# A change to a kernel

A Trainium2 kernel in raw Bass. Each change is traced through the code before it is run; then its result is given, and at the end why.

## The inputs

The reference program's inputs, by name, type and shape:

~~~text
x: float32 [8, 64, 2048]
ctx_4096: float32 [8, 1601, 2048]
L0_attn_w_q: float32 [2048, 4096]
L0_attn_w_k: float32 [2048, 1024]
L0_attn_w_v: float32 [2048, 1024]
L0_attn_w_o: float32 [4096, 2048]
L0_ffn_A_w: float32 [512, 2048]
L0_ffn_B_w: float32 [2048, 512]
L0_ffn_Wq_w: float32 [16, 2048]
L0_ffn_keys: float32 [64, 16]
~~~

## The kernel

This version passes the check below. Parts that the changes do not touch are left out, as marked.

~~~python
import concourse.bass as bass
from concourse import mybir
from contextlib import ExitStack
from dataclasses import dataclass
F32 = mybir.dt.float32
F32R = mybir.dt.float32r
I32 = mybir.dt.int32
ALU = mybir.AluOpType
ACT = mybir.ActivationFunctionType
AX = mybir.AxisListType
P = 128
B, LQ, D = 8, 64, 2048
LK = 1601
DC = D // P
# ... lines 15 to 24 left out
HALVES = 2
TILES = [[128] * 6 + [65], [128] * 6]
KEY0 = [0, sum(TILES[0])]
KEYS = [sum(t) for t in TILES]
# ... lines 29 to 34 left out
CHUNKS, UNITS = 4, 2
PER = DC // CHUNKS
STEPS = STAGES * PER
# ... lines 38 to 57 left out
def product_steps():
    at, step_of = {}, {}
    for h in range(STAGES):
        n = USES_OF[h % HALVES]
        for i in range(n):
            t = PER * (h + 1) + PV_AT + (i * PER // n if h < STAGES - 1 else i // JOINT)
# ... lines 64 to 73 left out
Q_AT = 2 * PER - 1
def side_transposes():
    at = {}
    for h in range(STAGES):
        t = PER * (h + 1) + PV_AT
# ... lines 79 to 82 left out
    for b in range(1, B):
        for u in range(CHUNKS):
            at[HALVES * PER * (b - 1) + Q_AT, u] = [("q", b, 4 * u + k) for k in range(4)]
# ... lines 86 to 108 left out
def kernel_program(nc, x, ctx, w_q, w_k, w_v, w_o, a_w, b_w, wq_w, keys, out):
# ... lines 110 to 112 left out
    with stack:
        row_bn = stack.enter_context(nc.sbuf_tensor("row_bn", [P, RT, NCOL, 6], F32))
        ps = stack.enter_context(nc.psum_tensor("ps", [P, 8, 512], F32))
# ... lines 116 to 160 left out
def cross_attention(nc, stack, x_rows, ctx, x1, x1_norm, ps, ident, ident_ready, x1_tiles, x1_ahead, row_bn,
# ... lines 162 to 178 left out
    xq = sb("xa_xq", [P, D])[0:LQ, :]
    ct = sb("xa_ct", [P, CHUNKS, KEYS[0] + 1])
    q_t = sb("xa_q_t", [P, 2, DC, LQ])
    e_t = sb("xa_e_t", [P, HALVES, JOINT, SIDES * LQ])
    e_odd = sb("xa_e_odd", [P, LQ])
    xr = sb("xa_xr", [LQ, D])
    acc = sb("xa_acc", [P, D])
    low = sb("xa_low", [LQ, 2, 512])
    expo = sb("xa_expo", [P, MAIN])
    odd_half = sb("xa_odd_half", [LQ, ODD])
    odd_s = sb("xa_odd_s", [LQ, ODD])
    odd_e = sb("xa_odd_e", [LQ, ODD])
    mx = sb("xa_mx", [P, HALVES])
    mx_low = sb("xa_mx_low", [LQ, HALVES])
    mx_odd = sb("xa_mx_odd", [LQ, 1])
    run_max = sb("xa_run_max", [LQ, HALVES])
    neg_max = sb("xa_neg_max", [P, HALVES])
    row_sum = sb("xa_row_sum", [P, HALVES])
    sum_low = sb("xa_sum_low", [LQ, HALVES])
    sum_odd = sb("xa_sum_odd", [LQ, 1])
    sums = sb("xa_sums", [LQ, HALVES])
    alpha = sb("xa_alpha", [P, 1])
    total = sb("xa_total", [LQ, 2])
    bn = sb("xa_bn", [LQ, NCOL, 6])
    mv = sb("xa_mv", [LQ, 2])
    rs_w = sb("xa_rs_w", [LQ, 4])
    out_bn = sb("xa_out_bn", [LQ, NCOL, 6])
    out_mv = sb("xa_out_mv", [LQ, 2])
    out_rs = sb("xa_out_rs", [LQ, 5])
    assert here[0] <= small_end
    ps_t = ps[:, 0:4, :].rearrange("p (u b) n -> p u (b n)", u=UNITS)
    ps_s = ps[:, 4:6, :]
    ps_q = ps[:, 4:6, :].rearrange("p b n -> p (b n)")
    pool_ready = sem("xa_pool_ready")
    raw_in = [[sem(f"xa_raw_in{x}{c}") for c in range(NCOL)] for x in range(HALVES)]
    xq_in = sem("xa_xq_in")
    xr_in = sem("xa_xr_in")
    q_ready = sem("xa_q_ready")
    t_done = sem("xa_t_done")
    first_copied = sem("xa_first_copied")
    second_copied = sem("xa_second_copied")
    first_q_done = sem("xa_first_q_done")
    first_q_out = sem("xa_first_q_out")
    s_done = [sem(f"xa_s_done{a}") for a in range(SIDES)]
    pv_done = [sem(f"xa_pv_done{a}") for a in range(SIDES)]
    odd_copied = sem("xa_odd_copied")
    max_done = sem("xa_max_done")
    max_low = sem("xa_max_low")
    neg_ready = sem("xa_neg_ready")
    stats_ready = sem("xa_stats_ready")
    e_ready = sem("xa_e_ready")
    alpha_ready = sem("xa_alpha_ready")
    sums_ready = sem("xa_sums_ready")
    first_out = sem("xa_first_out")
    rescaled = sem("xa_rescaled")
    low_ready = sem("xa_low_ready")
    folded = sem("xa_folded")
    first_low = sem("xa_first_low")
    rest_ready = sem("xa_rest_ready")
    finished = sem("xa_finished")
    stored = [sem(f"xa_stored{c}") for c in range(NCOL)]
    out_stats = sem("xa_out_stats")
    out_norm = sem("xa_out_norm")
    norm_stored = sem("xa_norm_stored")
    ahead_in = [sem(f"xa_ahead_in{r}") for r in range(RT - 1)]
    sixth_in = sem("xa_sixth_in")
    chain = sem("xa_chain")
    def column(c):
        return slice(c * 512, (c + 1) * 512)
    def side(a):
        return slice(a * LQ, (a + 1) * LQ)
    def group_bank(h, c):
        return ps[:, (6 if h < STAGES - 1 or c < 2 else 4) + c % 2, :]
    def both(eng, sems, n):
        for s in sems:
            eng.wait_ge(s, n)
    def group_over(h, c):
        return uses_before(h) + GROUP_END[h % HALVES][c] + 1
    def width(t):
        return KEYS[t // PER % HALVES] if t < STEPS else 0
    def side_parts(t, u):
        at = width(t)
        for what, n, k in SIDE.get((t, u), []):
            w = SIDES * LQ if what == "e" else LQ
            part = ps_t[:, u % UNITS, at:at + w]
            if what == "e":
                yield e_t[:, n % HALVES, k, :], part
            elif what == "odd":
                yield e_odd[0:ODD, :], part[0:ODD, :]
            else:
                yield q_t[:, n % 2, k, :], part
            at += w
    def side_copies(t, u):
        parts = list(side_parts(t, u))
        if parts and SIDE[t, u][0][0] == "q":
            what, b, k = SIDE[t, u][0]
            at = width(t)
            yield (q_t[:, b % 2, k:k + 4, :], ps_t[:, u % UNITS, at:at + 4 * LQ].rearrange("p (c q) -> p c q", q=LQ))
        else:
            yield from parts
    def cross_sync(sp, aside):
        def load_piece(b, x, c):
            for k0, k1, p0, p in loads[x]:
                sp.dma_start(raw[x][p0:p0 + p, c, k0:k1, :], keys_of(b, x, c, k0, k1, p0, p)).then_inc(raw_in[x][c], 16)
        def load_rows(b, dst, s):
            sp.dma_start(dst[:], x_rows[b * LQ:(b + 1) * LQ, :]).then_inc(s, 16)
        load_rows(0, xq, xq_in)
        order = [(x, c) for x in range(HALVES) for c in range(NCOL)]
        for n, (x, c) in enumerate(order):
            if n >= 2:
                px, pc = order[n - 2]
                sp.wait_ge(raw_in[px][pc], 16 * len(loads[px]))
            load_piece(0, x, c)
            if n == NCOL - 1:
                sp.wait_ge(first_q_done, 1)
                load_rows(1, xq, xq_in)
        load_rows(0, xr, xr_in)
        for t in range(ALL_STEPS):
            if t and t % (HALVES * PER) == 0:
                b = t // (HALVES * PER)
                if b + 1 < B:
                    sp.wait_ge(t_done, chunk_no(t, 0))
                    load_rows(b + 1, xq, xq_in)
            for h, c in groups_before(t, 1):
                b, x = divmod(h, HALVES)
                both(sp, pv_done, group_over(h, c))
                if b + 1 < B:
                    load_piece(b + 1, x, c)
                elif x == 0 and c == 0:
                    for i in range(NCOL):
                        sp.wait_ge(stored[i], 16 * (B - 1))
                    sp.dma_start(x1_tiles[RT - 1][0:LQ, :], x1[(B - 2) * LQ:(B - 1) * LQ, :]).then_inc(sixth_in, 16)
                elif x == 0 and c == 1:
                    sp.wait_ge(norm_stored, 16 * (B - 2))
                    for r in range(RT - 1):
                        sp.dma_start(x1_ahead[r][:], x1_norm[r * P:(r + 1) * P, :]).then_inc(ahead_in[r], 16)
            for h, c in groups_before(t, 1):
                b, x = divmod(h, HALVES)
                if x == 1 and b + 1 < B:
                    sp.wait_ge(finished, NCOL * b + c + 1)
                    sp.dma_start(x1[b * LQ:(b + 1) * LQ, column(c)], xr[:, column(c)]).then_inc(stored[c], 16)
            if t in STORE_AT:
                b = STORE_AT[t]
                sp.wait_ge(out_norm, b + 1)
                sp.dma_start(x1_norm[b * LQ:(b + 1) * LQ, :], xr[:]).then_inc(norm_stored, 16)
            if t in NEXT_AT:
                b = NEXT_AT[t]
                if b < B - 2:
                    sp.wait_ge(norm_stored, 16 * (b + 1))
                for c in range(NCOL):
                    sp.wait_ge(stored[c], 16 * (b + 1))
                load_rows(b + 1, xr, xr_in)
            if t in WEIGHT_LOAD_AT:
                aside(sp, WEIGHT_LOAD_AT.index(t))
    def cross_scalar(act, aside):
        act.wait_ge(first_q_done, 1)
        act.activation(q_t[:, 0, :, :], ps_q.rearrange("p (c q) -> p c q", q=LQ), ACT.Copy).then_inc(first_q_out, 1)
        def exponentials(h):
            b, x = divmod(h, HALVES)
            act.wait_ge(stats_ready, h + 1)
            act.activation(expo[:], ps_s[:, h % 2, 0:MAIN], ACT.Exp, bias=neg_max[:, x:x + 1],
                           accum_out=row_sum[:, x:x + 1]).then_inc(e_ready, 1)
            if x == 0:
                act.activation(odd_e[:], odd_s[:], ACT.Exp, bias=neg_max[0:LQ, 0:1],
                               accum_out=sum_odd[:]).then_inc(e_ready, 1)
            else:
                act.activation(alpha[0:LQ, :], run_max[:, 0:1], ACT.Exp,
                               bias=neg_max[0:LQ, 1:2]).then_inc(alpha_ready, 1)
                act.wait_ge(alpha_ready, 2 * b + 1)
                act.activation(alpha[LQ:P, :], alpha[0:LQ, :], ACT.Copy).then_inc(alpha_ready, 1)
                act.wait_ge(e_ready, 3 * (b + 1))
                act.activation(sum_low[:], row_sum[LQ:P, :], ACT.Copy).then_inc(sums_ready, 1)
        for t in range(ALL_STEPS):
            h, i = t // PER - 1, t % PER
            if t < STEPS:
                for u in range(CHUNKS):
                    act.wait_ge(t_done, chunk_no(t, u) + 1)
                    act.activation(ct[:, u, 0:512], ps_t[:, u % UNITS, 0:512], ACT.Copy).then_inc(first_copied, 1)
            if i == 0 and 0 <= h < STAGES:
                x = h % HALVES
                if x == 0:
                    both(act, s_done, h + 1)
                    act.activation(odd_half[:], ps_s[LQ:P, h % 2, MAIN:MAIN + ODD], ACT.Copy).then_inc(odd_copied, 1)
                act.wait_ge(max_done, h + 1)
                act.activation(mx_low[:, x:x + 1], mx[LQ:P, x:x + 1], ACT.Copy).then_inc(max_low, 1)
                act.wait_ge(neg_ready, h + 1)
                act.activation(neg_max[LQ:P, x:x + 1], neg_max[0:LQ, x:x + 1], ACT.Copy).then_inc(stats_ready, 1)
                exponentials(h)
            for gh, c in groups_before(t, 0):
                b, x = divmod(gh, HALVES)
                if x == 0 and b == B - 1:
                    both(act, pv_done, group_over(gh, c))
                    if c < 2:
                        act.wait_ge(folded, NCOL * b)
                    else:
                        act.wait_ge(first_out, NCOL * b + c - 1)
                    act.activation(low[:, c % 2, :], group_bank(gh, c)[LQ:P, :], ACT.Copy).then_inc(first_low, 1)
                elif x == 0:
                    both(act, pv_done, group_over(gh, c))
                    act.activation(acc[:, column(c)], group_bank(gh, c), ACT.Copy).then_inc(first_out, 1)
                else:
                    if b < B - 1:
                        act.wait_ge(rescaled, NCOL * b + c + 1)
                    else:
                        both(act, pv_done, group_over(gh, c))
                        if c < 2:
                            act.wait_ge(first_out, NCOL * B)
                        else:
                            act.wait_ge(finished, NCOL * b + c - 1)
                    act.activation(low[:, c % 2, :], group_bank(gh, c)[LQ:P, :], ACT.Copy).then_inc(low_ready, 1)
            if t in OUT_NORM_AT:
                b = OUT_NORM_AT[t]
                act.wait_ge(out_stats, b + 1)
                for c in range(NCOL):
                    act.wait_ge(stored[c], 16 * (b + 1))
                act.activation(xr[:], xr[:], ACT.Identity, bias=out_rs[:, 4:5], scale=out_rs[:, 0:1]).then_inc(out_norm, 1)
            if t in WEIGHT_SPLIT_AT:
                aside(act, WEIGHT_SPLIT_AT.index(t))
    def cross_vector(dve):
        links = [0]
        def link(ins):
            ins.then_inc(chain, 1)
            links[0] += 1
            dve.wait_ge(chain, links[0])
        def row_stats(c):
            ins = dve.bn_stats(bn[:, c, :], xq[:, column(c)])
            if c == NCOL - 1:
                link(ins)
        def layernorm_links():
            yield dve.bn_aggr(mv[:], bn[:])
            yield from rsqrt_steps(dve, rs_w, mv[:, 1:2])
        def normalize(c):
            ins = dve.tensor_scalar(xq[:, column(c)], xq[:, column(c)], mv[:, 0:1], rs_w[:, 0:1], ALU.subtract, ALU.mult)
            if c == NCOL - 1:
                ins.then_inc(q_ready, 1)
        dve.wait_ge(xq_in, 16)
        for c in range(NCOL):
            row_stats(c)
        for ins in layernorm_links():
            link(ins)
        for c in range(NCOL):
            normalize(c)
        def maxima(h):
            x = h % HALVES
            both(dve, s_done, h + 1)
            if x == 0:
                dve.wait_ge(odd_copied, h // HALVES + 1)
            dve.tensor_reduce(mx[:, x:x + 1], ps_s[:, h % 2, 0:MAIN], AX.X, ALU.max).then_inc(max_done, 1)
            if x == 0:
                link(dve.tensor_tensor(odd_s[:], ps_s[0:LQ, h % 2, MAIN:MAIN + ODD], odd_half[:], ALU.add))
                link(dve.tensor_reduce(mx_odd[:], odd_s[:], AX.X, ALU.max))
            dve.wait_ge(max_done, h + 1)
            dve.wait_ge(max_low, h + 1)
            other = mx_odd[:] if x == 0 else run_max[:, 0:1]
            link(dve.tensor_scalar(run_max[:, x:x + 1], mx[0:LQ, x:x + 1], mx_low[:, x:x + 1], other, ALU.max, ALU.max))
            dve.tensor_scalar(neg_max[0:LQ, x:x + 1], run_max[:, x:x + 1], -1.0, None, ALU.mult).then_inc(neg_ready, 1)
        def row_total(b):
            dve.wait_ge(e_ready, 3 * (b + 1))
            dve.wait_ge(sums_ready, b + 1)
            dve.wait_ge(alpha_ready, 2 * (b + 1))
            link(dve.tensor_scalar(sums[:, 0:1], row_sum[0:LQ, 0:1], sum_low[:, 0:1], sum_odd[:], ALU.add, ALU.add))
            link(dve.tensor_scalar(sums[:, 1:2], row_sum[0:LQ, 1:2], sum_low[:, 1:2], None, ALU.add))
            link(dve.tensor_scalar(total[:, 0:1], sums[:, 0:1], alpha[0:LQ, :], sums[:, 1:2], ALU.mult, ALU.add))
            link(dve.reciprocal(total[:, 1:2], total[:, 0:1]))
        def rescale(h, c):
            b = h // HALVES
            both(dve, pv_done, group_over(h, c))
            dve.wait_ge(first_out, NCOL * b + c + 1)
            bank = group_bank(h, c)
            dve.scalar_tensor_tensor(out=bank, in0=acc[:, column(c)], scalar=alpha[:, 0:1], in1=bank,
                                     op0=ALU.mult, op1=ALU.add).then_inc(rescaled, 1)
        def fold(h, c):
            bank = group_bank(h, c)[0:LQ, :]
            dve.wait_ge(low_ready, NCOL * (h // HALVES) + c + 1)
            dve.tensor_tensor(bank, bank, low[:, c % 2, :], ALU.add).then_inc(folded, 1)
        def finish(h, c):
            b = h // HALVES
            dve.wait_ge(folded, NCOL * b + c + 1)
            if c == 0:
                dve.wait_ge(xr_in, 16 * (b + 1))
            dve.scalar_tensor_tensor(out=xr[:, column(c)], in0=group_bank(h, c)[0:LQ, :], scalar=total[:, 1:2],
                                     in1=xr[:, column(c)], op0=ALU.mult, op1=ALU.add).then_inc(finished, 1)
        def first_fold(c):
            h = STAGES - 2
            both(dve, pv_done, group_over(h, c))
            dve.wait_ge(first_low, c + 1)
            dve.tensor_tensor(acc[0:LQ, column(c)], group_bank(h, c)[0:LQ, :], low[:, c % 2, :],
                              ALU.add).then_inc(first_out, 1)
        def last_rest(c):
            if c == 0:
                dve.wait_ge(first_out, NCOL * B)
                dve.wait_ge(xr_in, 16 * B)
                link(dve.tensor_scalar(total[:, 0:1], alpha[0:LQ, :], total[:, 1:2], None, ALU.mult))
            dve.scalar_tensor_tensor(out=acc[0:LQ, column(c)], in0=acc[0:LQ, column(c)], scalar=total[:, 0:1],
                                     in1=xr[:, column(c)], op0=ALU.mult, op1=ALU.add).then_inc(rest_ready, 1)
        def last_finish(c):
            h = STAGES - 1
            both(dve, pv_done, group_over(h, c))
            dve.wait_ge(rest_ready, c + 1)
            link(dve.scalar_tensor_tensor(out=acc[0:LQ, column(c)], in0=group_bank(h, c)[0:LQ, :], scalar=total[:, 1:2],
                                          in1=acc[0:LQ, column(c)], op0=ALU.mult, op1=ALU.add))
            dve.wait_ge(low_ready, NCOL * (B - 1) + c + 1)
            if c == 0:
                dve.wait_ge(sixth_in, 16)
            dve.scalar_tensor_tensor(out=x1_tiles[RT - 1][LQ:P, column(c)], in0=low[:, c % 2, :], scalar=total[:, 1:2],
                                     in1=acc[0:LQ, column(c)], op0=ALU.mult, op1=ALU.add).then_inc(finished, 1)
            out_row_stats(B - 1, c)
        def out_row_stats(b, c):
            dve.wait_ge(finished, NCOL * b + c + 1)
            if b == B - 1:
                ins = dve.bn_stats(row_bn[:, RT - 1, c, :], x1_tiles[RT - 1][:, column(c)])
            else:
                ins = dve.bn_stats(out_bn[:, c, :], xr[:, column(c)])
            if c == NCOL - 1:
                link(ins)
        def out_links():
            yield dve.bn_aggr(out_mv[:], out_bn[:])
            yield from rsqrt_steps(dve, out_rs, out_mv[:, 1:2])
        def some(links_left, n):
            for _ in range(n):
                ins = next(links_left, None)
                if ins is not None:
                    link(ins)
        norm = iter(())
        for t in range(ALL_STEPS):
            h, i = t // PER - 1, t % PER
            b, at = divmod(t, HALVES * PER)
            for u in chunks_at(t):
                dve.wait_ge(t_done, chunk_no(t, u) + 1)
                if t < STEPS:
                    ins = dve.tensor_copy(ct[:, u, 512:width(t)], ps_t[:, u % UNITS, 512:width(t)])
                for dst, src in side_copies(t, u):
                    ins = dve.tensor_copy(dst, src)
                ins.then_inc(second_copied, 1)
            if i == 0 and 0 <= h < STAGES:
                maxima(h)
            if i == 1 and h > 0 and h % HALVES == 1:
                row_total(h // HALVES)
            for gh, c in groups_before(t, 1):
                if gh % HALVES == 1 and gh // HALVES < B - 2:
                    out_row_stats(gh // HALVES, c)
            if t in OUT_LINKS_AT:
                some(out_links(), 11)
                dve.tensor_scalar(out_rs[:, 4:5], out_mv[:, 0:1], out_rs[:, 0:1], -1.0,
                                  ALU.mult, ALU.mult).then_inc(out_stats, 1)
            if b < B - 1:
                if at == STATS_AT[0]:
                    dve.wait_ge(xq_in, 16 * (b + 2))
                if at in STATS_AT:
                    row_stats(at - STATS_AT[0])
                if at == CHAIN_AT[0]:
                    norm = layernorm_links()
                if at in CHAIN_AT:
                    some(norm, 6)
                if at == NORM_AT:
                    for c in range(NCOL):
                        normalize(c)
            if t == E_LAST:
                first_fold(NCOL - 1)
            for gh, c in groups_before(t, 0):
                if gh == STAGES - 2:
                    if c < NCOL - 1:
                        first_fold(c)
                elif gh == STAGES - 1:
                    for n in ((0, 1), (2,), (3,), ())[c]:
                        last_rest(n)
                    last_finish(c)
                elif gh % HALVES == 1:
                    rescale(gh, c)
                    fold(gh, c)
                    finish(gh, c)
    def cross_tensor(pe):
        pe.wait_ge(ident_ready, 2)
        def transpose_chunk(t, u):
            stage, i = divmod(t, PER)
            b, x = divmod(stage, HALVES)
            n = chunk_no(t, u)
            if n >= UNITS:
                pe.wait_ge(first_copied, n - 1)
                pe.wait_ge(second_copied, n - 1)
            if u == 0:
                pe.wait_ge(raw_in[x][i], 16 * len(loads[x]) * (b + 1))
            for k, p in enumerate(TILES[x]):
                ins = pe.transpose(ps_t[:, u % UNITS, k * P:k * P + p], raw[x][0:p, i, k, u * P:(u + 1) * P], ident[0:p, 0:p])
            side_step(t, u, ins).then_inc(t_done, 1)
        def last_chunk(u):
            if u >= UNITS:
                pe.wait_ge(second_copied, chunk_no(STEPS, u) - 1)
            side_step(E_LAST, u, None).then_inc(t_done, 1)
        def side_step(t, u, ins):
            for (what, n, k), (dst, part) in zip(SIDE.get((t, u), []), side_parts(t, u)):
                if what == "q":
                    pe.wait_ge(q_ready, n + 1)
                    ins = pe.transpose(part, xq[:, k * P:(k + 1) * P], ident[0:LQ, 0:LQ])
                elif what == "e":
                    pe.wait_ge(e_ready, 3 * (n // HALVES) + (1 if n % HALVES == 0 else 3))
                    ins = pe.transpose(part, expo[:, k * P:(k + 1) * P], ident[:])
                else:
                    pe.wait_ge(e_ready, 3 * (n // HALVES) + 2)
                    ins = pe.transpose(part, odd_e[:], ident[0:LQ, 0:LQ])
            return ins
        def first_queries():
            pe.wait_ge(q_ready, 1)
            for c in range(DC):
                ins = pe.transpose(ps_q[:, c * LQ:(c + 1) * LQ], xq[:, c * P:(c + 1) * P], ident[0:LQ, 0:LQ])
            ins.then_inc(first_q_done, 1)
            pe.wait_ge(first_q_out, 1)
        def scores(t):
            stage, i = divmod(t, PER)
            b, x = divmod(stage, HALVES)
            bank = stage % 2
            if i == 0 and stage >= 2:
                pe.wait_ge(e_ready, 3 * ((stage - 2) // HALVES) + (1 if x == 0 else 3))
            for u in range(CHUNKS):
                pe.wait_ge(first_copied, chunk_no(t, u) + 1)
# ... lines 594 to 597 left out
                keys = ct[:, u, :]
# ... lines 599 to 604 left out
            if i == PER - 1:
# ... lines 606 to 629 left out
        for t in range(ALL_STEPS):
            for u in chunks_at(t):
# ... lines 632 to 635 left out
                if t == 0 and u == UNITS - 1:
# ... lines 637 to 691 left out
NZ = EXPERTS * RANK
ZC = NZ // P
SCALING = 2.0
ITEMS = ZC + NCOL
# ... lines 696 to 706 left out
def decoder(nc, stack, x1, w_q, w_k, w_v, w_o, a_w, b_w, wq_w, keys, ps, ident, ident_ready, rows, ahead, row_bn,
# ... lines 708 to 736 left out
    def after(name, shape, dt=F32):
# ... lines 738 to 759 left out
    expand = at("ff_expand", [EXPERTS, ZC, P], 152 * KIB)
    wq_sb = at("ff_wq", [RD, D], 128 * KIB)
    gates = at("ff_gates", [P, ZC, ROWS], 112 * KIB)
# ... lines 763 to 779 left out
    ps_t = ps[:, 2:5, :]
# ... lines 781 to 845 left out
    z_gated = sem("ff_z_gated")
# ... lines 847 to 916 left out
    def first_split(act, n):
        act.wait_ge(w_in[n], 16)
        act.activation(w_hi[:, n, :], raw[:, 1, :], ACT.Copy).then_inc(w_hi_done, 1)
    def decoder_sync(sp):
# ... lines 921 to 982 left out
        for m in range(ITEMS):
# ... lines 984 to 987 left out
            if m < ZC:
                sp.dma_start(raw[:, m % 2, :], a_w[m * P:(m + 1) * P, :]).then_inc(raw_in[m % 2], 16)
            else:
                sp.dma_start(raw[:, m % 2, :].rearrange("p (j n) -> p j n", j=4), b_v[m - ZC]).then_inc(raw_in[m % 2], 16)
# ... lines 992 to 997 left out
    def decoder_gpsimd(pool):
# ... lines 999 to 1057 left out
        pool.affine_select(out=e, in_=e, compare_op=ALU.not_equal, fill=SCALING, base=0,
                           pattern=[[-P // RANK, ZC], [-1, P // RANK], [0, RANK]],
                           channel_multiplier=1).then_inc(expand_ready, 1)
        pool.wait_ge(expand_ready, 2)
        for a in range(ZC):
# ... lines 1063 to 1065 left out
    def decoder_scalar(act):
        def split(g, n):
# ... lines 1068 to 1072 left out
            act.activation(w_hi[:, n % 2, :], raw[:, n % 2, :], ACT.Copy).then_inc(w_hi_done, 1)
        def next_split(g, n):
            act.wait_ge(w_in[n], 8 * item0(g + 1) + 16)
            act.wait_ge(wo_bank, banks0(g) + 2 * (WO_HALVES - 2 + 2 * n))
            act.activation(w_hi[:, n, :], raw[:, n, :], ACT.Copy).then_inc(w_hi_done, 1)
        def split_between(g):
            act.wait_ge(w_in[0], 8 * (item0(g) + load_no(g, EARLY_P)) + 16)
            for k, p in enumerate((3, 4)):
                act.wait_ge(wo_bank, banks0(g) + 2 * p + 2)
                part = slice(k * HALF_D, (k + 1) * HALF_D)
                act.activation(w_hi[:, 0, part], raw[:, 0, part], ACT.Copy).then_inc(w_hi_done, 1)
            act.wait_ge(w_in[1], 8 * (item0(g) + load_no(g, EARLY_P)) + 16)
            act.wait_ge(wo_bank, banks0(g) + 2 * PARTS)
            act.activation(w_hi[:, 1, :], raw[:, 1, :], ACT.Copy).then_inc(w_hi_done, 1)
        def split_half(g, j, p):
# ... lines 1088 to 1096 left out
            act.activation(half_slot(w_hi, p), half_source(p), ACT.Copy).then_inc(w_hi_done, 1)
        def first_high(n):
            q, r = FIRST_ORDER[n]
            act.wait_ge(nt_done, n + 1)
            act.activation(h_at(h_hi, q, r), quad(ps, first_bank(q, r)), ACT.Copy).then_inc(nt_hi, 1)
# ... lines 1102 to 1111 left out
        def probs_t(g):
            act.wait_ge(pt_done, g)
            act.activation(p_t[:], ps_p, ACT.Copy).then_inc(pt_out, 1)
        def heads_out(g, half):
            for b2 in range(2):
                act.wait_ge(pv_done, 4 * (g - 1) + 2 * half + b2 + 1)
                act.activation(o_rows(o_hi, half, b2), o_ps(b2), ACT.Copy).then_inc(o_hi_done, 1)
        def heads_copy(g, half):
            for b2 in range(2):
                act.wait_ge(pv_done, 4 * (g - 1) + 2 * half + b2 + 1)
                act.activation(o_fresh(half, b2), o_ps(b2 - 4 * half), ACT.Copy).then_inc(o_copied, 1)
        def heads_high(g):
            act.wait_ge(o_sums, 4 * g)
            act.activation(a_hi[:, 0:4, :, :], a_o[:], ACT.Copy).then_inc(a_hi_done, 1)
            act.activation(a_hi[:, 4:6, :, :], a_s[:], ACT.Copy).then_inc(a_hi_done, 1)
            act.activation(a_hi[:, 6:7, :, :], a_t[:], ACT.Copy).then_inc(a_hi_done, 1)
        def projections(g):
# ... lines 1129 to 1132 left out
            for n, what in enumerate(PROJ):
# ... lines 1134 to 1136 left out
                act.activation(dst, ps_mm[:, n % 2, :].rearrange("p (b q) -> p b q", q=LQ), ACT.Copy).then_inc(proj_out, 1)
# ... lines 1138 to 1144 left out
                if what == "q1":
                    act.wait_ge(vt_done, g + 1)
                    act.activation(v[:], quad(ps_o, 0), ACT.Copy).then_inc(v_out, 1)
                if not n_wo and what == "k":
                    act.wait_ge(wq_done, 1)
                    act.wait_ge(wq_zero, 1)
                    act.activation(wq_t[:, 0:DC * WQ_W].rearrange("p (c r) -> p c r", r=WQ_W)[:, :, 0:RD],
                                   ps_wq[:, 0:DC * RD].rearrange("p (c r) -> p c r", r=RD), ACT.Copy)
                    act.activation(keys_t[:], ps_wq[0:RD, DC * RD:DC * RD + EXPERTS], ACT.Copy).then_inc(wq_hi, 1)
# ... lines 1154 to 1179 left out
        act.activation(fourth_hi[:], normed[:, 1, :], ACT.Copy).then_inc(fourth_hi_done, 1)
# ... lines 1181 to 1184 left out
        act.activation(strip(h_hi), sixteen(raw[:, 1, :]), ACT.Copy).then_inc(w_hi_done, 1)
# ... lines 1186 to 1189 left out
        act.activation(w_hi[:, 1, :], normed[:, 0, :], ACT.Copy).then_inc(third_hi_done, 1)
        def evacuate(what, m, q):
            n = T_N[what, m, q]
            act.wait_ge(t_done, n + 1)
            if what == "h":
                act.activation(h_slot(h_hi, QUADS * m + q), quad(ps_t, n % T_BANKS), ACT.Copy).then_inc(hi_done, 1)
            else:
                act.activation(item_slot(m)[0][:, q * 512:(q + 1) * 512], ps_t[:, n % T_BANKS, :], ACT.Copy).then_inc(hi_done, 1)
        def z_high(a):
            act.wait_ge(z_gated, a + 1)
            act.activation(z_hi[:, a, :], z[:, a % 2, :], ACT.Copy).then_inc(z_hi_done, 1)
# ... lines 1201 to 1214 left out
        act.activation(q_half[:], ps_r[WQ_LO:WQ_LO + RD, 0, :], ACT.Copy).then_inc(q_half_out, 1)
# ... lines 1216 to 1221 left out
        act.activation(gate_t[:], ps_r[0:EXPERTS, 2, :], ACT.Copy).then_inc(gt_out, 1)
        evacuate("w", 2, 2)
        for a in range(ZC):
            act.wait_ge(gx_done, a + 1)
            act.activation(gates[:, a, :], ps_r[:, a % 2, :], ACT.Copy).then_inc(gx_out, 1)
# ... lines 1227 to 1229 left out
        for m in range(3, ITEMS):
            for q in range(4):
                evacuate("w", m, q)
            if m - 1 < ZC:
                z_high(m - 1)
    def decoder_vector(dve):
# ... lines 1236 to 1240 left out
        for ins in row_rsqrt_steps(dve, row_bn, mv, rs_w, RT - 1):
# ... lines 1242 to 1361 left out
        def evacuate(what, m, q):
            n = T_N[what, m, q]
            dve.wait_ge(hi_done, n + 1)
            if what == "h":
                dve.tensor_tensor(h_slot(h_lo, QUADS * m + q), quad(ps_t, n % T_BANKS),
                                  h_slot(h_hi, QUADS * m + q).bitcast(F32), ALU.subtract).then_inc(lo_done, 1)
            else:
                part = slice(q * 512, (q + 1) * 512)
                hi, lo = item_slot(m)
                dve.tensor_tensor(lo[:, part], ps_t[:, n % T_BANKS, :], hi[:, part].bitcast(F32),
                                  ALU.subtract).then_inc(lo_done, 1)
        def layernorm(r):
            for ins in row_rsqrt_steps(dve, row_bn, mv, rs_w, r):
                link(ins)
            dve.tensor_scalar(shift[:, r:r + 1], mv[:, r, 0:1], rs_w[:, 0, r:r + 1], -1.0,
                              ALU.mult, ALU.mult).then_inc(ln_ready, 1)
            if r:
                dve.wait_ge(t_done, T_N["h", r - 1, 3] + 1)
            dve.tensor_scalar(normed[:, 0, D // 2:D], rows[r][:, D // 2:D], mv[:, r, 0:1], rs_w[:, 0, r:r + 1],
                              ALU.subtract, ALU.mult).then_inc(norm_dve, 1)
        def gate_z(a):
            dve.wait_ge(z_done, a + 1)
            dve.wait_ge(gx_out, a + 1)
            if a >= 2:
                dve.wait_ge(z_lo_done, a - 1)
            dve.tensor_tensor(z[:, a % 2, :], ps_mm[:, a % 2, :], gates[:, a, :], ALU.mult).then_inc(z_gated, 1)
        heads_low(GROUPS, 1)
        dve.wait_ge(third_hi_done, 1)
        dve.tensor_tensor(w_lo[:, 1, :], normed[:, 0, :], w_hi[:, 1, :].bitcast(F32),
                          ALU.subtract).then_inc(third_lo_done, 1)
        for r in range(RT):
            for i, c in enumerate(ENDING_WO):
                n = NCOL * r + i
                add_rows(GROUPS, n, r, c)
                dve.wait_ge(wo_added, ADD0 + WO_BEFORE + n + 1)
                ins = dve.bn_stats(row_bn[:, r, c, :], rows[r][:, c * 512:(c + 1) * 512])
                if r == 0:
                    evacuate("w", 0, i)
                elif i in (1, 2):
                    evacuate("h", r - 1, 2 * i - 2)
                    evacuate("h", r - 1, 2 * i - 1)
            link(ins)
            layernorm(r)
        for q in range(QUADS):
            evacuate("h", RT - 1, q)
        for q in range(3):
            evacuate("w", 1, q)
        dve.wait_ge(q_half_out, 1)
        dve.tensor_tensor(qr_t[:], ps_r[0:RD, 0, :], q_half[:], ALU.add).then_inc(q_ready, 1)
        evacuate("w", 1, 3)
        dve.wait_ge(sc_done, 1)
        link(dve.tensor_copy(sc[:], ps_r[:, 1, 0:RT * EXPERTS].rearrange("p (r e) -> p r e", r=RT)))
        for r in range(RT):
            i = dve.max(best[:, r, 0:8], sc[:, r, :])
        link(i)
        dve.tensor_tensor(shifted[:], sc[:], best[:, :, 0:1].to_broadcast([P, RT, EXPERTS]),
                          ALU.subtract).then_inc(sc_shifted, 1)
        for r in range(RT):
            i = dve.match_replace(out=rest[:, 0, r, :], in_to_replace=best[:, r, 0:8], in_values=sc[:, r, :],
                                  imm_value=-3.0e38)
        link(i)
        for r in range(RT):
            i = dve.max(best[:, r, 8:16], rest[:, 0, r, :])
        link(i)
        for r in range(RT):
            i = dve.match_replace(out=rest[:, 1, r, :], in_to_replace=best[:, r, 8:16], in_values=rest[:, 0, r, :],
                                  imm_value=-3.0e38)
        link(i)
        link(dve.tensor_tensor(chosen[:], rest[:, 1, :, :], sc[:], ALU.not_equal))
        dve.wait_ge(exp_done, 1)
        link(dve.tensor_tensor(chosen[:], chosen[:], expo[:], ALU.mult))
        link(dve.tensor_reduce(g_sum[:], chosen[:], AX.X, ALU.add))
        link(dve.reciprocal(g_inv[:], g_sum[:]))
        dve.tensor_tensor(gate[:], chosen[:], g_inv[:].unsqueeze(2).to_broadcast([P, RT, EXPERTS]),
                          ALU.mult).then_inc(gate_ready, 1)
        evacuate("w", 2, 0)
        evacuate("w", 2, 1)
        evacuate("w", 2, 2)
        gate_z(0)
        evacuate("w", 2, 3)
        gate_z(1)
        for m in range(3, ZC + 1):
            for q in range(4):
                evacuate("w", m, q)
            gate_z(m - 1)
        for c in range(NCOL):
            for r in range(RT):
                n = RT * c + r
                dve.wait_ge(o_done, n + 1)
                part = rows[r][:, c * 512:(c + 1) * 512]
                dve.tensor_tensor(part, part, ps_mm[:, n % 2, :], ALU.add).then_inc(o_added, 1)
                if ZC + c + 1 < ITEMS:
                    evacuate("w", ZC + c + 1, r)
    def decoder_tensor(pe):
        def first_quad(q, r):
            if q == 0 and r < RT - 1:
                pe.wait_ge(over.ahead_in[r], 16)
            elif q == 1 and r < RT - 1:
                pe.wait_ge(over.finished, NCOL * (B - 1) + r + 1)
            elif q == 1:
                pe.wait_ge(nt_lo, 1)
            elif q:
                pe.wait_ge(nt_lo, RT * q)
            if r == RT - 1 and q % 2 == 0:
                pe.wait_ge(x1_norm_dve if q else x1_norm_act, 1)
            src = ahead[r] if r < RT - 1 else normed[:, 1, :]
            for c in range(4 * q, 4 * q + 4):
                i = pe.transpose(ps[:, first_bank(q, r), c % 4 * P:(c % 4 + 1) * P], src[:, c * P:(c + 1) * P], ident[:])
            i.then_inc(nt_done, 1)
        def first_rows(q):
            for r in range(RT):
                first_quad(q, r)
        for q, r in FIRST_ORDER[:2 * RT]:
            if (q, r) == (0, RT - 1):
                keep_busy(pe, ps[:, 0, 0:P], ident, DRAIN_FILL)
            first_quad(q, r)
        def project(g, n):
            slot = n % 2
            pe.wait_ge(w_lo_done, item_no(g, n))
            if not isinstance(g, int) and n >= EARLY_P:
                pe.wait_ge(wo_added, evac_no(g, PARTS - 1, n - EARLY_P))
            if n < 2 and not (isinstance(g, int) and g == 0):
                pe.wait_ge(wo_added, ADD0 + banks0(g) - 2)
            elif n >= 2:
                pe.wait_ge(proj_out, NP * g + n - 1)
            for c in range(DC):
                if isinstance(g, int) and g == 0 and n == 0 and c % 4 == 0:
                    pe.wait_ge(nt_lo, RT * (c // 4 + 1))
                    if 4 <= c < 12:
                        first_rows(c // 4 + 1)
                col = slice(c * HD, (c + 1) * HD)
                i = three_products(pe, ps_mm[:, n % 2, :], w_hi[:, slot, col], w_lo[:, slot, col],
                                   h_hi[:, c, :], h_lo[:, c, :], c == 0, c == DC - 1)
            i.then_inc(proj_done, 1)
        def attend_scores(g):
            pe.wait_ge(proj_out, NP * g)
            if not isinstance(g, int) or g <= LAST:
                pe.wait_ge(wo_added, ADD0 + banks0(g) - 2)
            for r in range(RT):
                for hp in range(2):
                    for b2 in range(2):
                        q0 = (2 * r + b2) * LQ
                        i = pe.matmul(ps_s[:, (2 * r + hp) * 2 + b2, :], q_t[:, 2 * r + b2, 2 * hp:2 * hp + 2, :],
                                      k_t[:, q0:q0 + LQ], start=True, stop=True)
            i.then_inc(s_done, 1)
        def probs_transpose(g):
            pe.wait_ge(prob_ready, g)
            if not isinstance(g, int) or g <= LAST:
                pe.wait_ge(wo_added, ADD0 + banks0(g))
            for u in range(2 * RT):
                i = pe.transpose(ps_p[:, u, :], prob[:, 2 * u:2 * u + 2, :], ident[:])
            i.then_inc(pt_done, 1)
        def attend_values(g, half):
            if half == 0:
                pe.wait_ge(pt_out, g)
                pe.wait_ge(v_out, g)
            else:
                if isinstance(g, int):
                    pe.wait_ge(o_lo_done, 4 * (g - LAST) + 2)
            for b2 in range(2):
                part = slice(b2 * LQ, (b2 + 1) * LQ)
                for r2 in range(2):
                    r = 2 * half + r2
                    bank = ps_s_banks if half and not isinstance(g, int) else ps_o
                    i = pe.matmul(bank[:, b2, r2 * 256:(r2 + 1) * 256], v[part, r, :], p_t[part, 2 * r:2 * r + 2, :],
# ... lines 1527 to 1627 left out
        def t_slot(what, m, q):
# ... lines 1629 to 1638 left out
            for c in range(4):
                if what == "h":
                    src = normed[:, 0, (4 * q + c) * P:(4 * q + c + 1) * P]
                else:
                    at = (4 * q + c) * P if m < ZC else c * 512 + q * P
                    src = raw[:, m % 2, at:at + P]
                i = pe.transpose(ps_t[:, n % T_BANKS, c * P:(c + 1) * P], src, ident[:])
# ... lines 1646 to 1674 left out
                    t_slot("h", r - 1, 2 * i - 2)
                    t_slot("h", r - 1, 2 * i - 1)
        def down_part(a, c, cols):
            hi, lo = item_slot(a)
            col = slice(c * P, (c + 1) * P)
            return three_products(pe, ps_mm[:, a % 2, cols], hi[:, col], lo[:, col],
                                  h_hi[:, c, cols], h_lo[:, c, cols], c == 0, c == DC - 1)
        pe.wait_ge(wo_added, ADD0 + WO_BEFORE + NCOL * RT)
        pe.wait_ge(lo_done, T_N["h", RT - 2, QUADS - 1] + 1)
        for c in range(DC):
            down_part(0, c, slice(0, EARLY))
        for q in range(QUADS):
            t_slot("h", RT - 1, q)
        for q in range(3):
            t_slot("w", 1, q)
        pe.wait_ge(lo_done, T_N["h", RT - 1, QUADS - 1] + 1)
        pe.wait_ge(wq_ready, 1)
        for c in range(DC):
            pe.matmul(ps_r[:, 0, :], wq_t[:, c * WQ_W:c * WQ_W + P], h_hi[:, c, :], start=c == 0, stop=False)
            i = pe.matmul(ps_r[:, 0, :], wq_t[:, c * WQ_W:c * WQ_W + P], h_lo[:, c, :], start=False, stop=c == DC - 1)
        i.then_inc(q_done, 1)
        for c in range(DC):
            i = down_part(0, c, slice(EARLY, ROWS))
        i.then_inc(z_done, 1)
        t_slot("w", 1, 3)
        pe.wait_ge(q_ready, 1)
        pe.wait_ge(wq_hi, 1)
        for r in range(RT):
            i = pe.matmul(ps_r[:, 1, r * EXPERTS:(r + 1) * EXPERTS], qr_t[:, r * P:(r + 1) * P], keys_t[:],
                          start=True, stop=True)
        i.then_inc(sc_done, 1)
        def gate_transpose():
            pe.wait_ge(gate_ready, 1)
            for r in range(RT):
                i = pe.transpose(ps_r[0:EXPERTS, 2, r * P:(r + 1) * P], gate[:, r, :], ident[:])
            i.then_inc(gt_done, 1)
        def expand_gates():
            pe.wait_ge(expand_ready, 2)
            pe.wait_ge(gt_out, 1)
            for a in range(ZC):
                if a >= 2:
                    pe.wait_ge(gx_out, a - 1)
                pe.matmul(ps_r[:, a % 2, :], expand[:, a, :], gate_t[:], start=True, stop=True).then_inc(gx_done, 1)
        def down(a):
            if a >= 2:
                pe.wait_ge(z_gated, a - 1)
            for q in range(4):
                pe.wait_ge(lo_done, T_N["w", a, q] + 1)
                for c in range(4 * q, 4 * q + 4):
                    i = down_part(a, c, slice(0, ROWS))
                if a == 1 and q == 2:
                    gate_transpose()
                elif q < 3:
                    t_slot("w", a + 1, q)
            i.then_inc(z_done, 1)
            if a == 1:
                t_slot("w", 2, 2)
                expand_gates()
            t_slot("w", a + 1, 3)
        def up(c):
            m = ZC + c
            hi, lo = item_slot(m)
            for r in range(RT):
                n = RT * c + r
                if n >= 2:
                    pe.wait_ge(o_added, n - 1)
                for a in range(ZC):
                    if c == 0 and r == 0:
                        pe.wait_ge(z_lo_done, a + 1)
                    if r == 0:
                        pe.wait_ge(lo_done, T_N["w", m, a] + 1)
                    col = slice(r * P, (r + 1) * P)
                    wc = slice(a * 512, (a + 1) * 512)
                    i = three_products(pe, ps_mm[:, n % 2, :], z_hi[:, a, col], z_lo[:, a, col],
                                       hi[:, wc], lo[:, wc], a == 0, a == ZC - 1)
                i.then_inc(o_done, 1)
                if m + 1 < ITEMS:
                    t_slot("w", m + 1, r)
        for a in range(1, ZC):
            down(a)
        pe.wait_ge(z_gated, ZC)
        for c in range(NCOL):
            up(c)
    return (decoder_sync, decoder_gpsimd, decoder_scalar, decoder_vector, decoder_tensor), first_load, first_split
_INS = ['x', 'ctx_4096', 'L0_attn_w_q', 'L0_attn_w_k', 'L0_attn_w_v', 'L0_attn_w_o', 'L0_ffn_A_w', 'L0_ffn_B_w',
        'L0_ffn_Wq_w', 'L0_ffn_keys']
def kernel(**inputs):
    import numpy as _np
    import concourse.bacc as _bacc
    from concourse.bass_utils import run_bass_kernel_spmd as _run
    nc = _bacc.Bacc("TRN2", target_bir_lowering=False, num_devices=1)
    arrays, args = {}, []
    for name in _INS:
        a = _np.ascontiguousarray(inputs[name])
        arrays[f"in_{name}"] = a
        args.append(nc.dram_tensor(f"in_{name}", a.shape, mybir.dt.from_np(a.dtype), kind="ExternalInput").ap())
    args.append(nc.dram_tensor("out_x", (B, LQ, D), F32, kind="ExternalOutput").ap())
    kernel_program(nc, *args)
    r = _run(nc, [arrays], core_ids=[0])
    return r.results[0]["out_x"]
~~~

## The check

Each version is built for the chip and then run in the instruction-level simulator with its race detector on. The run must end, and the outputs must be finite and agree with the reference within bounds. A version can fail by a data race, a semaphore race, a deadlock, NaN or inf, wrong values, a read of memory that it has not written, or a refusal by the build. The simulator fills memory that was never written with NaN and refuses most reads of bytes that still belong to an earlier tile.

## Change 1, to the kernel above

~~~diff
--- before.py
+++ after.py
@@ -256,6 +256,8 @@
         return uses_before(h) + GROUP_END[h % HALVES][c] + 1
     def width(t):
         return KEYS[t // PER % HALVES] if t < STEPS else 0
+    def act_width(t):
+        return (448, 400)[t // PER % HALVES]
     def side_parts(t, u):
         at = width(t)
         for what, n, k in SIDE.get((t, u), []):
@@ -353,7 +355,7 @@
             if t < STEPS:
                 for u in range(CHUNKS):
                     act.wait_ge(t_done, chunk_no(t, u) + 1)
-                    act.activation(ct[:, u, 0:512], ps_t[:, u % UNITS, 0:512], ACT.Copy).then_inc(first_copied, 1)
+                    act.activation(ct[:, u, 0:act_width(t)], ps_t[:, u % UNITS, 0:act_width(t)], ACT.Copy).then_inc(first_copied, 1)
             if i == 0 and 0 <= h < STAGES:
                 x = h % HALVES
                 if x == 0:
@@ -506,7 +508,7 @@
             for u in chunks_at(t):
                 dve.wait_ge(t_done, chunk_no(t, u) + 1)
                 if t < STEPS:
-                    ins = dve.tensor_copy(ct[:, u, 512:width(t)], ps_t[:, u % UNITS, 512:width(t)])
+                    ins = dve.tensor_copy(ct[:, u, act_width(t):width(t)], ps_t[:, u % UNITS, act_width(t):width(t)])
                 for dst, src in side_copies(t, u):
                     ins = dve.tensor_copy(dst, src)
                 ins.then_inc(second_copied, 1)
~~~

### Trace

1. The diff, hunk by hunk.
   - Hunk 1 adds `act_width(t)`, which gives 448 for half 0 and 400 for half 1.
   - Hunk 2 narrows the ScalarE copy of `ps_t[:, u % UNITS, ...]` into `ct[:, u, ...]` from columns 0:512 to 0:448 or 0:400. It still increments `first_copied`.
   - Hunk 3 moves the start of the VectorE copy from 512 to 448 or 400, up to `width(t)`. `second_copied` stays on the last VectorE copy of the chunk.
   - No semaphore, wait or buffer is added.

2. Index arithmetic. `KEYS` is 6·128+65 = 833 for half 0 and 768 for half 1. At t=0, stage 0, ScalarE takes 0:448 and VectorE 448:833. With PER = 16/4 = 4, t=4 is stage 1: ScalarE takes 0:400 and VectorE 400:768. The last step, t = STEPS−1, is in an odd stage if STAGES is a whole number of batches, so it splits at 400. Each split tiles 0:width with no gap or overlap, and `ct` has `KEYS[0] + 1` = 834 columns. `act_width` is called only where `t < STEPS`, on both engines. Every byte of `ct` that was written before is still written.

3. Does PE overwrite a unit before both copies have read it? `transpose_chunk` waits `first_copied` ≥ n−1 and `second_copied` ≥ n−1 when n ≥ UNITS. For n=2 both counts must be 1, so chunk 0 has been fully read by both engines. Moving the boundary inside the chunk leaves both waits covering the union, so this closes.

4. Does the score matmul read `ct` columns 448:512 after only `first_copied`? `scores` shows `pe.wait_ge(first_copied, chunk_no(t, u) + 1)`; the lines after it and the matmuls are left out. Whether columns 400:512 are covered by a `second_copied` wait cannot be settled from the printed lines. It stays open and is not counted as a fault.

5. PSUM banks. `ps_t = ps[:, 0:4, :].rearrange("p (u b) n -> p u (b n)", u=UNITS)` gives each unit two banks of 512 fp32 columns. Unit 0 is banks 0 and 1, unit 1 is banks 2 and 3. Before the change ScalarE read columns 0:512, exactly the unit's first bank, and VectorE read from 512 on, exactly its second. The side copies start at `width(t)` ≥ 768, also in the second bank.
   After it, at t=0, u=0, ScalarE reads bank 0 columns 0:448. VectorE reads bank 0 columns 448:512 and then bank 1 columns 0:321. At t=4 ScalarE reads bank 0 columns 0:400 and VectorE reads 400:512 of it. Both reads cover all 128 partitions, so they share all four quadrants.

6. Are those two reads ordered? ScalarE has `act.wait_ge(t_done, chunk_no(t, u) + 1)` and VectorE has `dve.wait_ge(t_done, chunk_no(t, u) + 1)`. Both are released by the same PE increment. The ScalarE copy does not wait for `second_copied`, nor the VectorE copy for `first_copied`; only PE is shown waiting on those for this unit. VectorE starts on the shared bank at its first elements while ScalarE's 448-element stream runs. Nothing orders the pair.

7. Does a read against a read count? The Trainium skill's page on PSUM says that ScalarE and VectorE on one bank and quadrant at once raise `PSUM_COLLISION`, two reads included, even at disjoint columns. It adds that colliding readers mostly get wrong data. Disjoint columns therefore do not excuse the pair.

8. How do the neighbouring lines treat a shared bank? In `maxima`, for x == 0, VectorE waits `odd_copied` before a reduction of `ps_s` columns 0:MAIN that does not use `odd_half`. That keeps it off the bank while ScalarE reads it. In `last_finish`, VectorE reads partitions 0:LQ (64) while ScalarE may read LQ:P of the same bank, which are different quadrants. In the decoder, `evacuate` on VectorE waits `hi_done` from ScalarE. The new pair has no separation of either kind.

9. Operand legality. A VectorE fp32 read starting at column 400 or 448 is element-aligned. The access runs over two adjacent banks, and the skill's advanced page says one instruction may read several banks. One PSUM input and an SBUF output are legal, so no refusal is seen.

10. Weighing. No wait is lost that could deadlock, and no unwritten byte appears in the printed lines. The fault that stands is the unordered ScalarE and VectorE access to the first bank of each unit, from chunk 0 onward and in every chunk where the engines meet. The forecast is a PSUM bank conflict. The doubt is whether the detector counts two reads as one; if it does not, the remaining printed lines support a pass.

Verdict before the run: it fails with a data race (chance of passing: 27 in 100).

### Result

The version failed with a data race.

~~~text
PsumBankConflict: PSUM bank conflict (core 0): Activation READ(ps) and the earlier DVE READ(ps) both use PSUM bank 0, partitions 0-31, and nothing orders them: the earlier instruction is DVE instruction #20 and engine Activation is only synchronized with DVE instructions through #19.
Prior Instruction I-2315 : DVE TensorCopy wait:S[xa_t_done]>=1 out=[dt.float32@xa_ct_60_set+448:[[3336, 128], [1, 385]]] in=[dt.float32@ps_set+448:[[4096, 128], [1, 385]]]  update:S[xa_second_copied]++1
Current Instruction I-910 : ACT Activation wait:S[xa_t_done]>=1 out=[dt.float32@xa_ct_60_set:[[3336, 128], [1, 448]]] in=[dt.float32@ps_set:[[4096, 128], [1, 448]], 0, 1, 0] func=ActivationFunctionType.Copy  update:S[xa_first_copied]++1
~~~

## Trying a fix

Steps 5 and 6 found this. The DVE read from column 448 (385 columns) and the Activation read of 448 columns meet in bank 0, both released by `xa_t_done` at 1. VectorE needs a `first_copied` wait in every chunk; both splits stay.

~~~diff
--- before.py
+++ after.py
@@ -509,4 +509,5 @@
                 dve.wait_ge(t_done, chunk_no(t, u) + 1)
                 if t < STEPS:
+                    dve.wait_ge(first_copied, chunk_no(t, u) + 1)
                     ins = dve.tensor_copy(ct[:, u, act_width(t):width(t)], ps_t[:, u % UNITS, act_width(t):width(t)])
                 for dst, src in side_copies(t, u):
~~~

VectorE now reads each unit only after ScalarE's copy of that chunk has finished, and PE's existing waits order the next writes. ScalarE's copy does not wait for VectorE's copy of the same chunk, so no direct cycle appears. Remaining doubts are a cycle through left-out PE lines, and a score matmul that reads columns from 400 or 448 up to 512 after `first_copied` alone. Both seem unlikely. Chance of passing: 82 in 100.

The patched version passed the check.

The run confirms that `first_copied` orders the two reads, with no deadlock or second fault shown; it was not run on a chip. The split at 448 and 400 stays. The wait orders more than needed: it also holds back the reads from column 512 on, in a bank ScalarE does not read. VectorE could copy 512:width(t) before the wait and only the shared bank's columns after it. "VectorE needs a `first_copied` wait" is too strong: what is needed is an order between the two reads of the shared bank, in either direction.

## Why change 1 failed

The deciding rule is that two engines' reads in one PSUM bank and quadrant conflict even at disjoint columns; the message and the Trainium skill's PSUM page give it. Before the change the split at 512 was the bank boundary inside each unit, so the copies needed no order. By that page a chip would be harmed if the reads overlap in time: `PSUM_COLLISION`, and mostly wrong data. Release by one increment makes overlap likely; not run on a chip.

The trace in hindsight. Steps 5 to 7 decided it: the two-bank unit, the shared `t_done` release, and the rule that reads collide too.

Step 8 holds: the quadrants differ for LQ = 64, and the first reduction in `maxima` does not use `odd_half`. The next instruction there, the `tensor_tensor` into `odd_s`, does use it, so the wait also covers that data; its early place keeps the first reduction off the bank.

Step 5 has one false part: "The side copies start at `width(t)` ≥ 768" holds only for t < STEPS. From t = STEPS on `width(t)` is 0, so a side copy there starts in the unit's first bank. ScalarE makes no `ct` copy at those steps, so the verdict does not rest on it.

Step 10's doubt, whether two reads count, is settled by the message. Step 4 rested on left-out lines. The patched version keeps the moved boundary, adds no wait on PE and passes the race detector, so PE's reads of columns 400:512 are ordered after VectorE's copy; which line does it is not printed.

To carry over. When a change moves the column at which ScalarE and VectorE divide a PSUM region, check that the new column is still a bank boundary (a multiple of 512 fp32 from the start of a bank), that the two accesses lie in different quadrants, or that a wait orders them.
